# A change to a kernel

A Trainium2 kernel in raw Bass. Each change is traced through the code before it is run; then its result is given, and at the end why.

## The inputs

From the reference program:

~~~python
kernel_name = 'mk_macaron_d2_jaxref_r8_16f5ef'
~~~

The reference program's inputs, by name, type and shape:

~~~text
L0_attn_x: float32 [2, 2048, 128]
L0_attn_ln_w: float32 [128]
L0_attn_ln_b: float32 [128]
L0_attn_in_proj_w: float32 [772, 128]
L0_attn_conv_w: float32 [512, 4]
L0_attn_conv_b: float32 [512]
L0_attn_dt_bias: float32 [4]
L0_attn_A_log: float32 [4]
L0_attn_D: float32 [4]
L0_attn_norm_w: float32 [256]
L0_attn_out_proj_w: float32 [128, 256]
L0_ffn_weight: float32 [128, 128]
L0_ffn_gate_w: float32 [8, 128]
L0_ffn_lora_U: float32 [8, 16, 128]
L0_ffn_lora_V: float32 [8, 128, 16]
L1_attn_Wq: float32 [128, 128]
L1_attn_bq: float32 [128]
L1_attn_Wk: float32 [128, 128]
L1_attn_bk: float32 [128]
L1_attn_Wv: float32 [128, 128]
L1_attn_bv: float32 [128]
L1_attn_Wp: float32 [128, 128]
L1_attn_bp: float32 [128]
L1_ffn_gate_w: float32 [8, 128]
L1_ffn_experts_gate_up: float32 [8, 352, 128]
L1_ffn_experts_down: float32 [8, 128, 176]
L1_ffn_shared_gate_w: float32 [352, 128]
L1_ffn_shared_up_w: float32 [352, 128]
L1_ffn_shared_down_w: float32 [128, 352]
L1_ffn_shared_expert_gate_w: float32 [1, 128]
~~~

## The kernel

This version passes the check below. Parts that the changes do not touch are left out, as marked.

~~~python
from contextlib import ExitStack
from itertools import accumulate
import numpy as np
import concourse.bass as bass
import concourse.mybir as mybir
from concourse.alu_op_type import AluOpType as ALU
ACT = mybir.ActivationFunctionType
F32 = mybir.dt.float32
BF16 = mybir.dt.bfloat16
U32 = mybir.dt.uint32
I32 = mybir.dt.int32
AX = mybir.AxisListType
P = 128
BATCH, SEQ, DM = 2, 2048, 128
TILES_PER_BLOCK = 4
T4 = range(TILES_PER_BLOCK)
BT = TILES_PER_BLOCK * P
NBLK = BATCH * SEQ // BT
BLK_PER_BATCH = SEQ // BT
E0, RANK = 8, 16
UG = E0 * RANK + E0
HEADS, HDIM, DSTATE, DCONV = 4, 64, 128, 4
DINNER = HEADS * HDIM
XBC_CHUNKS = (DINNER + 2 * DSTATE) // P
# ... lines 25 to 30 stand in the diff
SCH = 3
SCW = -(-ISHARED // (2 * SCH)) * 2
GATES = E1 + 1
GB = 2
NGROUP = NBLK // GB
NT = GB * TILES_PER_BLOCK
# ... lines 37 to 46 left out
PROJ_W = (XBC_CHUNKS * P, DINNER + HEADS, XBC_CHUNKS * DCONV, XBC_CHUNKS, 1, 1)
SCAN_W = (HEADS, HEADS, HEADS, DINNER // P, DINNER // P * DM, P, P)
GATES_W = (E1, GATES, E1 * E1, NT, MAXT, SCH * SCW, SCH * SCW, SCH * DM)
ATTN_W = (AHEADS, QKV, QKV, DM, DM)
EPS = 1e-5
ATANH = [2.0 / (2 * k + 1) for k in range(8)]
STEP = 26.1
# ... lines 54 to 59 stand in the diff
SORTED_AT = 10.8
PAIR_AT = 25.3
PACE = 3.12
COMBINED_AT = 14.9
KV_AT = 73.0
SECOND_AT = [189.0, 216.0, 233.0, 282.0, 336.0, 338.0, 462.0, 452.0]
# ... lines 66 to 71 stand in the diff
SECOND = [FIRST[7] + t for t in SECOND_AT]
GATED = [t + GATED_AT for t in FINISH] + [t + GATED_AGAIN_AT for t in SECOND]
SORTED = [GATED[GB * g + GB - 1] + SORTED_AT for g in range(ROUNDS * NGROUP)]
PAIR = [[SORTED[g] + PAIR_AT + PACE * k for k in range(PAIRS)] for g in range(ROUNDS * NGROUP)]
COMBINED = [PAIR[i // GB][-1] + COMBINED_AT + 10.0 * (i % GB) for i in range(ROUNDS * NBLK)]
# ... lines 77 to 86 stand in the diff
sx0 sx1 sx2 sx3 e_tr e_xT e_gu e_silu e_h e_trh e_hT e_down e_y sy0 sy1 sy2 sy3 gather0 gather1 c_add store
k_var k_rstd k_shift k_xn k_turn k_xT k_qkv k_bias k_sub k_exp k_k k_q k_ctx k_ctxsum k_cm
# ... lines 89 to 101 left out
    def up(self, name, by=1, late=None):
        self.step[name] = by
        self.times[name].append(self.now + (late or (self.late if by == 1 else TRANSFER)))
        return self.sems[name], by
# ... lines 106 to 130 left out
    def wait_ge(self, name, value):
        if value > self.seen.get(name, 0):
            self.seen[name] = value
            assert self.signals.when(name, value) is not None or name == "const", (name, value)
            self.engine.wait_ge(self.signals.sems[name], value)
class Bank:
    def __init__(self, tile):
        self.tile, self.freed = tile, ("const", 0)
class Two:
    def __init__(self, tile, banks):
        self.tile, self.banks = tile, banks
    def frees(self, name, value):
        for bank in self.banks:
            bank.freed = (name, value)
class Banks:
    def __init__(self, psum, signals):
        self.psum, self.signals, self.held = psum, signals, {}
        self.banks = [Bank(psum[:, n, :]) for n in range(8)]
    def free(self, n, begin=0.0):
        freed = [self.signals.when(*k.freed) for k in self.banks]
        spans = [(freed[k:k + n], k) for k in range(9 - n)]
        return sorted((max(*span, begin), -k if n == 1 else k) for span, k in spans if None not in span)
    def take(self, key):
        self.held[key] = self.banks[-self.free(1, self.signals.since)[0][1]]
        return self.held[key]
# ... lines 156 to 159 left out
    def tile(self, *key):
        return self.held[key].tile
# ... lines 162 to 164 left out
        before = {}
# ... lines 166 to 195 left out
        self.piece, self.before, self.done = piece, before, -1
# ... lines 197 to 205 left out
        self.banks = [(1 if name == "bank" else 2, n) for name, n in needs if name in ("bank", "two")]
# ... lines 207 to 225 left out
def build(nc, d, out):
    with ExitStack() as ctx:
        def sb(name, shape, dt=F32):
            return ctx.enter_context(nc.sbuf_tensor(name, shape, dt))
        def ring(name, shape, n=2, dt=F32):
            return [sb(f"{name}{i}", shape, dt) for i in range(n)]
        def turned(tiles):
            return [t[:, :, :].rearrange("p j c -> p (j c)") for t in tiles]
        S = Signals({name: ctx.enter_context(nc.semaphore(name)) for name in SEMAPHORES})
        xs = sb("xs", [P, NBLK * TILES_PER_BLOCK, DM])
        ones = sb("ones", [P, P])
# ... lines 237 to 243 left out
        w_ffn0 = sb("w_ffn0", [P, sum(FFN0_W)])
        ident, w0, ug0, v0 = views(w_ffn0, *FFN0_W)
        w_proj = sb("w_proj", [P, sum(PROJ_W)])
        xbc_w, zdt_w, conv_w, conv_b, ln_w, ln_b = views(w_proj, *PROJ_W)
        conv_w = rows_of(conv_w, XBC_CHUNKS)
        w_scan = sb("w_scan", [P, sum(SCAN_W)])
        dt_bias, a_log, d_skip, norm_w, out_w, tri_incl, tri_strict = views(w_scan, *SCAN_W)
        out_w = rows_of(out_w, DINNER // P)
        w_gates = sb("w_gates", [P, sum(GATES_W)])
        first_key, gate1, below, tile_start, slot_tile, sg_w, su_w, sd_w = views(w_gates, *GATES_W)
        below, sd_w = rows_of(below, E1), rows_of(sd_w, SCH)
        w_attn = sb("w_attn", [P, sum(ATTN_W)])
        head_mask, qkv_w, qkv_b, p_w, p_b = views(w_attn, *ATTN_W)
        a_exp = sb("a_exp", [P, HEADS])
        gu_w = sb("gu_w", [P, E1 * 2 * IEXP])
        d_w = sb("d_w", [IHALF, E1 * 2 * DM])
        banks = Banks(ctx.enter_context(nc.psum_tensor("psum", [P, 8, 512], F32)), S)
        LNW = 4 * 6 + 4 * 2 + 4 + 4 + 4
        f0_ln = ring("f0_ln", [P, LNW])
        f0_xn = ring("f0_xn", [P, 4, DM])
        f0_xT = turned(f0_xn)
        f0_ex = ring("f0_ex", [P, 2, 2, E0])
        f0_gg = ring("f0_gg", [P, 2, 2, E0])
        f0_mx = ring("f0_mx", [P, 3, 2, 2])
# ... lines 268 to 275 stand in the diff
        m_g = ring("m_g", [P, 4, DINNER])
        m_dt = ring("m_dt", [P, 11, 4 * HEADS])
        m_ex = ring("m_ex", [P, 3, 4 * HEADS])
        m_rs = ring("m_rs", [P, 3, 4])
        m_seg = ring("m_seg", [P, HEADS, P])
        m_et = m_seg
        m_ch = ring("m_ch", [P, 10 * P], CHUNKS)
# ... lines 283 to 311 left out
        k_xT = turned(k_xn)
        k_qkv = ring("k_qkv", [P, 4, VW])
        k_st = sb("k_st", [P, 3, 4 * 2 * AHEADS])
# ... lines 315 to 320 stand in the diff
        o_oT = turned(o_o)
        sorted_x = [nc.dram_tensor(f"sorted_x{i}", [MAXT * P, DM], F32, kind="Internal").ap() for i in range(2)]
        sorted_y = [nc.dram_tensor(f"sorted_y{i}", [MAXT * P, DM], F32, kind="Internal").ap() for i in range(2)]
        x_tiles = d["x"].rearrange("(t p) c -> p t c", p=P)
# ... lines 325 to 332 left out
        def per_head(ap):
            return ap.unsqueeze(2).broadcast_to([P, HEADS, HDIM])
# ... lines 335 to 337 left out
        def m_ln_parts(t):
            two = lambda a: t[:, a:a + 8].rearrange("p (k j) -> p k j", k=2)
# ... lines 340 to 345 stand in the diff
                on.wait_ge("const", 3)
                for _ in range(int(S.filled - FILLED * late / FILLER)):
                    e.matmul(bank.tile[:, 0:P], ones[:, :], ones[:, :], start=True, stop=True)
                S.filled = 0
# ... lines 350 to 353 left out
            def ffn0(i):
                T, _, b = FFN0[i]
                s = i % 2
                yield T + 4.0, 0.43, ("bank", 1), ("w_ffn0", 16), ("f0_xn", i + 1)
                bank = banks.take(("f0_x", i))
                on.wait_ge(*bank.freed)
                keep_busy(bank)
                on.wait_ge("w_ffn0", 16)
                on.wait_ge("f0_xn", i + 1)
                transposes(bank, lambda j: f0_xn[s][:, j, :]).then_inc(*S.up("f0_turn"))
                bank.freed = ("f0_xT", i + 1)
                yield T + 5.5, 0.93, ("two", 1), ("f0_xT", i + 1)
                two = banks.take_two(("f0_ug", i))
                on.wait_ge(*two.banks[0].freed)
                on.wait_ge(*two.banks[1].freed)
                keep_busy(two.banks[1])
                on.wait_ge("f0_xT", i + 1)
                for j in T4:
                    last = e.matmul(two.banks[j // 2].tile[:, (j % 2) * UG:(j % 2 + 1) * UG], f0_xT[s][:, j * P:(j + 1) * P],
                                    ug0[:, :], start=True, stop=True)
                last.then_inc(*S.up("f0_ug"))
                two.frees("f0_tg", i + 1)
                yield T + 10.0, 0.44, ("bank", 1), ("f0_tg", i + 1)
                bank = banks.take(("f0_tg", i))
                on.wait_ge(*bank.freed)
                keep_busy(bank)
                on.wait_ge("f0_tg", i + 1)
                transposes(bank, lambda j: f0_tg[s][:, j, :]).then_inc(*S.up("f0_tgT"))
                bank.freed = ("f0_tT", i + 1)
                yield T + 11.5, 1.78, ("bank", 1), ("f0_tT", i + 1)
                bank = banks.take(("f0_out", i))
                on.wait_ge(*bank.freed)
                keep_busy(bank)
                on.wait_ge("f0_tT", i + 1)
                for j in T4:
                    o = bank.tile[:, j * P:(j + 1) * P]
                    e.matmul(o, f0_xT[s][:, j * P:(j + 1) * P], w0[:, :], start=True, stop=False)
                    last = e.matmul(o, f0_tT[s][:, j * P:(j + 1) * P], v0[:, :], start=False, stop=True)
                last.then_inc(*S.up("f0_out"))
                bank.freed = ("f0_res", i + 1)
                yield None
            def mamba(b):
                T, s, first = MAMBA[b], b % 2, b % BLK_PER_BATCH == 0
                xT, cv, dtt = m_xT[s], m_cv[s], m_dt[s]
                dt3 = dtt[:, :, :].rearrange("p k (j h) -> p k j h", h=HEADS)
                yield T + 8.0, 0.44, ("bank", 1), ("m_xn", b + 1)
                bank = banks.take(("m_x", b))
                on.wait_ge(*bank.freed)
                keep_busy(bank)
                on.wait_ge("m_xn", b + 1)
                transposes(bank, lambda j: m_xb[s][:, j, :]).then_inc(*S.up("m_turn"))
                bank.freed = ("m_xT", b + 1)
                for j in T4:
                    yield T + 9.5 + j * 0.6, 0.43, ("bank", 1), ("m_z", 4 * b + j), ("w_proj", 16), ("m_xT", b + 1), ("m_out", b - 1), ("m_gated", 4 * b - 4)
                    bank = banks.take(("m_z", 4 * b + j))
                    on.wait_ge(*bank.freed)
                    keep_busy(bank)
                    on.wait_ge("w_proj", 16)
                    on.wait_ge("m_xT", b + 1)
# ... lines 413 to 425 stand in the diff
                keep_busy(bank)
                on.wait_ge("w_scan", 16)
                on.wait_ge("const", 3)
                on.wait_ge("m_dta", b + 1)
                n = 4 * HEADS
                e.matmul(bank.tile[:, 0:n], tri_incl[:, :], dtt[:, 9, :], start=True, stop=True)
                e.matmul(bank.tile[:, n:2 * n], tri_strict[:, :], dtt[:, 9, :], start=True, stop=True)
                e.matmul(bank.tile[:, 2 * n:3 * n], ones[:, :], dtt[:, 9, :],
                         start=True, stop=True).then_inc(*S.up("m_sums"))
                bank.freed = ("m_exps", b + 1)
                yield None
            def chunk(b, j):
                s, first = b % 2, b % BLK_PER_BATCH == 0
                cv = m_cv[s]
# ... lines 440 to 455 stand in the diff
                bank = banks.take(("m_D", k))
                on.wait_ge(*bank.freed)
                on.wait_ge("m_seg", k + 1)
                e.matmul(bank.tile[:, :], tri_strict[:, :], m_seg[k % 2][:, :, :].rearrange("p h t -> p (h t)"),
                         start=True, stop=True).then_inc(*S.up("m_D"))
                bank.freed = ("m_decay", k + 1)
                yield t + 4.0, 0.43, ("bank", 1), ("m_xds", k + 1)
# ... lines 463 to 465 left out
                on.wait_ge("m_xds", k + 1)
                e.matmul(bank.tile[:, 0:DINNER], ch[:, 2 * P:3 * P], ch[:, 6 * P:8 * P],
                         start=True, stop=True).then_inc(*S.up("m_S"))
# ... lines 469 to 478 left out
                on.wait_ge("m_M", k + 1)
                on.wait_ge("m_xdt", k + 1)
# ... lines 481 to 484 left out
                last.then_inc(*S.up("m_Y"))
                bank.freed = ("m_y", k + 1)
                yield None
            def finish(b):
                T, s = FINISH[b], b % 2
                for c in range(DINNER // P):
# ... lines 491 to 494 left out
                    on.wait_ge("m_gated", 4 * b + 4)
# ... lines 496 to 506 left out
                last.then_inc(*S.up("m_out"))
                bank.freed = ("m_res", b + 1)
                yield None
            def gates(i):
# ... lines 511 to 523 left out
                on.wait_ge("w_gates", 16)
# ... lines 525 to 555 left out
            def sort(g):
# ... lines 557 to 561 left out
                on.wait_ge("const", 8)
# ... lines 563 to 568 left out
            def experts(g, t):
# ... lines 570 to 579 left out
                on.wait_ge("w_experts", 16 * 2)
# ... lines 581 to 611 left out
            def attn_kv(b):
# ... lines 613 to 620 left out
                for j in T4:
# ... lines 622 to 625 left out
                    on.wait_ge("w_attn", 16)
# ... lines 627 to 634 left out
                on.wait_ge("const", 8)
# ... lines 636 to 642 left out
            def attn_out(b):
# ... lines 644 to 650 left out
                transposes(bank, lambda j: a_q[b % BLK_PER_BATCH][:, j, :]).then_inc(*S.up("o_turn"))
# ... lines 652 to 658 left out
                on.wait_ge("k_cm", b // BLK_PER_BATCH + 1)
# ... lines 660 to 687 left out
        def vector_program(e, on):
# ... lines 689 to 709 left out
                _, mv, _, rstd, shifted = ln_parts(t)
                e.scalar_tensor_tensor(shifted, mv[:, :, 0], -1.0, rstd, ALU.mult, ALU.mult).then_inc(*S.up(done))
# ... lines 712 to 722 stand in the diff
                on.wait_ge("f0_rstd", i + 1)
                shift(f0_ln[s], "f0_shift")
                yield T + 6.6, 0.4, ("f0_ug", i + 1)
                ex, mx, sm, rs, gg = f0_ex[s], f0_mx[s][:, 0, :, :], f0_mx[s][:, 1, :, :], f0_mx[s][:, 2, :, :], f0_gg[s]
                ug = banks.tile("f0_ug", i)[:, :, 0:2 * UG].rearrange("p k (j c) -> p k j c", c=UG)
                logits = ug[:, :, :, E0 * RANK:]
                wide = lambda ap: ap.unsqueeze(3).broadcast_to([P, 2, 2, E0])
                on.wait_ge("f0_ug", i + 1)
                own(e.tensor_reduce(mx, logits, AX.X, ALU.max))
                settled()
                e.tensor_tensor(ex[:, :, :, :], logits, wide(mx), ALU.subtract).then_inc(*S.up("f0_sub"))
                yield T + 7.5, 1.4, ("f0_exp", i + 1), ("f0_out", i - 1)
                on.wait_ge("f0_exp", i + 1)
                own(e.tensor_reduce(sm, ex[:, :, :, :], AX.X, ALU.add))
                settled()
                own(e.reciprocal(rs, sm))
                settled()
                own(e.scalar_tensor_tensor(gg[:, :, :, :], ex[:, :, :, :], 1.0 / RANK, wide(rs), ALU.mult, ALU.mult))
                settled()
                on.wait_ge("f0_out", i - 1)
                for k in range(2):
                    last = e.tensor_tensor(f0_tg[s][:, 2 * k:2 * k + 2, :].rearrange("p j (e r) -> p j e r", r=RANK),
                                           ug[:, k, :, 0:E0 * RANK].rearrange("p j (e r) -> p j e r", r=RANK),
                                           gg[:, k, :, :].unsqueeze(3).broadcast_to([P, 2, E0, RANK]), ALU.mult)
                last.then_inc(*S.up("f0_tg"))
                yield T + 13.0, 0.68, ("f0_out", i + 1)
                on.wait_ge("f0_out", i + 1)
                e.scalar_tensor_tensor(x, banks.tile("f0_out", i)[:, :].rearrange("p (j c) -> p j c", c=DM), 0.5, x,
                                       ALU.mult, ALU.add).then_inc(*S.up("f0_res"))
                yield None
            def mamba(b):
                T, s, first, x = MAMBA[b], b % 2, b % BLK_PER_BATCH == 0, blk(b)
                dtt, cv, g, ex = m_dt[s], m_cv[s], m_g[s], m_ex[s]
# ... lines 756 to 767 left out
                e.tensor_scalar(grown, rstd[:, 0, :], 1.0, None, ALU.add).then_inc(*S.up("m_shift"))
                for j in T4:
                    yield T + 11.0 + 0.6 * j, 0.16, ("m_dtraw", 4 * b + j), ("m_silu_z", 4 * b + j + 1), ("m_gated", 4 * b - 4), ("w_scan", 16)
                    on.wait_ge("w_scan", 16)
                    on.wait_ge("m_gated", 4 * b - 4)
# ... lines 773 to 797 left out
                own(e.scalar_tensor_tensor(row(8), row(0), 0.0, row(7), ALU.max, ALU.add))
                settled()
# ... lines 800 to 809 stand in the diff
                        v = e.scalar_tensor_tensor(cv[:, c, :], pre[:, tap:tap + BT], conv_w[:, c, tap:tap + 1], cv[:, c, :],
                                                   ALU.mult, ALU.add)
                        if tap < HALO - 1:
                            own(v)
                            settled()
                    v.then_inc(*S.up("m_conv"))
# ... lines 816 to 819 left out
            def chunk(b, j):
# ... lines 821 to 827 left out
                on.wait_ge("m_G", k + 1)
                e.tensor_tensor(gm, banks.tile("m_G", k)[:, 0:P], tri_incl[:, :], ALU.mult).then_inc(*S.up("m_gm"))
                yield t + 2.5, 0.82, ("m_decay", k + 1), ("m_gm", k + 1)
                on.wait_ge("m_decay", k + 1)
                on.wait_ge("m_gm", k + 1)
                e.tensor_tensor(et[:, :, :], et[:, :, :], gm.unsqueeze(1).broadcast_to([P, HEADS, P]),
                                ALU.mult).then_inc(*S.up("m_M"))
                yield t + 5.0, 0.42, ("m_S", k + 1), ("m_Y", k - 1), ("m_stateq", carried(k + 1))
                on.wait_ge("m_S", k + 1)
                on.wait_ge("m_Y", k - 1)
                if first and j == 0:
                    on.wait_ge("m_stateq", carried(k))
                    e.tensor_copy(new[:, :], banks.tile("m_S", k)[:, 0:DINNER]).then_inc(*S.up("m_state"))
                else:
                    on.wait_ge("m_stateq", carried(k + 1))
                    e.tensor_tensor(new[:, :], state_q[:, :], banks.tile("m_S", k)[:, 0:DINNER],
                                    ALU.add).then_inc(*S.up("m_state"))
                yield t + 6.0, 1.27, ("m_Y", k + 1), ("m_dx", k + 1)
                ybank = banks.tile("m_Y", k)
                on.wait_ge("m_Y", k + 1)
                on.wait_ge("m_dx", k + 1)
# ... lines 849 to 857 left out
            def finish(b):
                T, s, x = FINISH[b], b % 2, blk(b)
                yield T + 5.0, 1.15, ("m_out", b + 1), ("m_rrms", b + 1), ("m_sum", b + 1)
                on.wait_ge("m_out", b + 1)
# ... lines 862 to 864 left out
                    last = e.scalar_tensor_tensor(x[:, j, :], banks.tile("m_out", b)[:, j * P:(j + 1) * P],
                                                  m_rs[s][:, 2, j:j + 1], x[:, j, :], ALU.mult, ALU.add)
                last.then_inc(*S.up("m_res"))
                yield None
            def gates(i):
# ... lines 870 to 887 left out
                most, first, again = (g_s[s][:, k, :] for k in range(3))
# ... lines 889 to 892 left out
                on.wait_ge("w_gates", 16)
# ... lines 894 to 948 left out
            def sort(g):
# ... lines 950 to 955 left out
                on.wait_ge("const", 8)
# ... lines 957 to 1039 left out
            def attn_kv(b):
# ... lines 1041 to 1050 left out
                on.wait_ge("w_attn", 16)
# ... lines 1052 to 1076 left out
                on.wait_ge("o_addq", b - BLK_PER_BATCH + 1)
                on.wait_ge("o_turn", b - BLK_PER_BATCH + 1)
# ... lines 1079 to 1116 left out
            on.wait_ge("const", 1)
# ... lines 1118 to 1123 left out
        def scalar_program(e, on):
            def normalise(dst, src, t, done):
                _, _, _, rstd, shifted = ln_parts(t)
                for j in T4:
                    last = e.activation(dst[:, j, :], src[:, j, :], ACT.Identity, scale=rstd[:, j:j + 1],
                                        bias=shifted[:, j:j + 1])
                last.then_inc(*S.up(done))
            def copy(dst, src, done):
                e.activation(dst, src, ACT.Copy).then_inc(*S.up(done))
            def ffn0(i):
                T, _, b = FFN0[i]
                s = i % 2
                yield T + 3.0, 1.65, ("f0_shift", i + 1), ("f0_out", i - 1)
                on.wait_ge("f0_shift", i + 1)
                on.wait_ge("f0_out", i - 1)
                normalise(f0_xn[s], blk(b), f0_ln[s], "f0_xn")
                yield T + 4.7, 0.6, ("f0_turn", i + 1)
                on.wait_ge("f0_turn", i + 1)
                copy(f0_xT[s][:, :], banks.tile("f0_x", i)[:, :], "f0_xT")
                yield T + 7.2, 0.23, "exp", ("f0_sub", i + 1)
                on.wait_ge("f0_sub", i + 1)
                ex = f0_ex[s][:, :, :, :]
                e.activation(ex, ex, ACT.Exp).then_inc(*S.up("f0_exp"))
                yield T + 10.7, 0.6, ("f0_tgT", i + 1)
                on.wait_ge("f0_tgT", i + 1)
                copy(f0_tT[s][:, :], banks.tile("f0_tg", i)[:, :], "f0_tT")
                yield None
            def mamba(b):
# ... lines 1152 to 1167 stand in the diff
                    yield T + 10.2 + 0.6 * j, 0.38, "silu", ("m_silu_z", 4 * b + j), ("m_z", 4 * b + j + 1), ("m_out", b - 1)
# ... lines 1169 to 1177 stand in the diff
                    on.wait_ge("m_conv", k - 3)
                    on.wait_ge("m_halo_out", k - 3)
                    e.activation(pre[:, HALO:HALO + BT], bank[:, :], ACT.Copy)
                    on.wait_ge("m_Y", 4 * b - 4)
                    e.activation(cv[:, c, :], bank[:, :], ACT.Identity, scale=conv_w[:, c, HALO:HALO + 1],
                                 bias=conv_b[:, c:c + 1]).then_inc(*S.up("m_tap"))
                yield T + 23.2, 0.21, "exp", ("m_sums", b + 1), ("m_y", 4 * b - 4), ("m_stateq", carried(4 * b - 4))
                on.wait_ge("m_sums", b + 1)
                on.wait_ge("m_y", 4 * b - 4)
                on.wait_ge("m_stateq", carried(4 * b - 4))
                e.activation(ex[:, :, :], banks.tile("m_sums", b)[:, 0:12 * HEADS].rearrange("p (k n) -> p k n", k=3),
                             ACT.Exp).then_inc(*S.up("m_exps"))
                yield None
            def residual(b):
# ... lines 1192 to 1195 left out
                for j in T4:
                    last = e.activation(x[:, j, :], x[:, j, :], ACT.Identity, scale=grown[:, j:j + 1],
                                        bias=shifted[:, 0, j:j + 1])
                last.then_inc(*S.up("m_sum"))
                yield None
            def softplus(b):
                dtt = m_dt[b % 2]
                yield MAMBA[b] + 13.6, 0.21, "exp", ("m_neg", b + 1)
# ... lines 1204 to 1212 stand in the diff
            def chunk(b, j):
                s, g = b % 2, m_g[b % 2]
                t, k = CHUNK[b][j], 4 * b + j
                yield t + 1.0, 1.1, "exp", ("m_tr", k + 1), ("m_gated", k + 1 - CHUNKS), ("m_D", k + 1)
                on.wait_ge("m_tr", k + 1)
                on.wait_ge("m_gated", k + 1 - CHUNKS)
                copy(m_ch[k % CHUNKS][:, 0:3 * P], banks.tile("m_tr", k)[:, 0:3 * P], "m_xt")
                on.wait_ge("m_D", k + 1)
                e.activation(m_et[k % 2][:, :, :], banks.tile("m_D", k)[:, :].rearrange("p (h t) -> p h t", h=HEADS),
                             ACT.Exp).then_inc(*S.up("m_decay"))
                yield t + 10.0, 0.4, ("m_gated", k + 1), ("m_rrms", b - 1), ("m_res", b - 1), ("m_sq", k)
                on.wait_ge("m_gated", k + 1)
                on.wait_ge("m_rrms", b - 1)
                on.wait_ge("m_res", b - 1)
# ... lines 1227 to 1229 left out
            def finish(b):
                T, s = FINISH[b], b % 2
                for c in range(DINNER // P):
# ... lines 1233 to 1236 left out
                    e.activation(m_gT[s][:, c, :], banks.tile("m_gT", k)[:, :], ACT.Copy,
                                 scale=norm_w[:, c:c + 1]).then_inc(*S.up("m_gT"))
                yield None
            def gates(i):
# ... lines 1241 to 1257 left out
                e.activation(g_s[s][:, 6, :], logits[:, :, E1], ACT.Exp, scale=-1.0).then_inc(*S.up("g_sgexp"))
                e.activation(g_g[s][:, 0, :], g_g[s][:, 0, :], ACT.Exp).then_inc(*S.up("g_exp"))
                for c in range(SCH):
# ... lines 1261 to 1264 left out
                    e.activation(s_sg[s][0:SCW, c, :], banks.tile("s_gate", k)[0:SCW, :], ACT.Silu).then_inc(*S.up("s_silu"))
                yield None
            def experts(g, t):
# ... lines 1268 to 1276 left out
                e.activation(h, banks.tile("e_gu", k)[:, 0:m, 0:IEXP], ACT.Silu).then_inc(*S.up("e_silu"))
# ... lines 1278 to 1305 left out
            def decays():
                yield MAMBA[0] + 3.5, 0.1, "exp", ("w_scan", 16)
                on.wait_ge("w_scan", 16)
                e.activation(a_exp[:, :], a_log[:, :], ACT.Exp).then_inc(*S.up("a_exp"))
                yield None
            e.dma_start(w_ffn0[:, :], d["w_ffn0"]).then_inc(*S.up("w_ffn0", 16))
# ... lines 1312 to 1318 stand in the diff
                  + [attn_kv(b) for b in range(NBLK)] + [attn_out(b) for b in range(NBLK)])
        def gpsimd_program(e, on):
            def inverse_root(t, done):
                _, _, veps, rstd, _ = ln_parts(t)
                on.wait_ge("const", 1)
                e.tensor_tensor(rstd, veps, neghalf[:, :], ALU.pow).then_inc(*S.up(done))
            def ffn0(i):
                yield FFN0[i][0] + 2.0, 1.02, ("f0_var", i + 1)
                on.wait_ge("f0_var", i + 1)
                inverse_root(f0_ln[i % 2], "f0_rstd")
                yield None
            def mamba(b):
                T, s, first, x = MAMBA[b], b % 2, b % BLK_PER_BATCH == 0, blk(b)
                dtt, ex, g, rs = m_dt[s], m_ex[s], m_g[s], m_rs[s]
                _, veps, rstd, _, _ = m_ln_parts(m_ln[s])
                yield T + 2.0, 1.64, ("m_var", b + 1)
# ... lines 1335 to 1343 stand in the diff
                        e.memset(pre[:, 0:HALO], 0.0).then_inc(*S.up("m_halo_in"))
# ... lines 1345 to 1356 stand in the diff
                dtt, ex, g = m_dt[b % 2], m_ex[b % 2], m_g[b % 2]
                t, k = CHUNK[b][j], 4 * b + j
                hj = slice(j * HEADS, (j + 1) * HEADS)
                ch = m_ch[k % CHUNKS]
# ... lines 1361 to 1364 left out
                on.wait_ge("m_Y", k - 1)
                e.tensor_tensor(m_seg[k % 2][:, :, :], tri_incl[:, :].unsqueeze(1).broadcast_to([P, HEADS, P]),
                                dtt[:, 9, hj].unsqueeze(2).broadcast_to([P, HEADS, P]), ALU.mult).then_inc(*S.up("m_seg"))
                yield t + 1.5, 1.73, ("m_xt", k + 1), ("m_gated", k + 1 - CHUNKS), ("m_dtr", b + 1)
                on.wait_ge("m_xt", k + 1)
                on.wait_ge("m_gated", k + 1 - CHUNKS)
                e.tensor_tensor(heads(x_dt), xh, per_head(dtt[:, 8, hj]), ALU.mult).then_inc(*S.up("m_xdt"))
                on.wait_ge("m_dtr", b + 1)
                e.tensor_tensor(heads(x_dtr), xh, per_head(dtt[:, 10, hj]), ALU.mult).then_inc(*S.up("m_xds"))
                e.tensor_tensor(heads(x_d), xh, per_head(d_skip[:, :]), ALU.mult).then_inc(*S.up("m_dx"))
# ... lines 1375 to 1383 left out
                e.tensor_tensor(g[:, j, :], ch[:, 8 * P:10 * P], g[:, j, :], ALU.mult).then_inc(*S.up("m_gated"))
                yield None
            def finish(b):
# ... lines 1387 to 1389 left out
                on.wait_ge("m_res", b - 1)
# ... lines 1391 to 1455 left out
            def attn_out(b):
# ... lines 1457 to 1459 left out
                on.wait_ge("w_attn", 16)
                e.tensor_tensor(x, x, p_b[:, :].unsqueeze(1).broadcast_to([P, 4, DM]), ALU.add).then_inc(*S.up("o_bias"))
                yield T + 6.0, 1.23, ("o_div", b + 1)
                on.wait_ge("o_div", b + 1)
                e.tensor_tensor(o_o[0][:, :, :], o_o[0][:, :, :], a_q[b % BLK_PER_BATCH][:, :, :], ALU.add).then_inc(*S.up("o_addq"))
                yield None
            e.memset(neghalf[:, :], -0.5).then_inc(*S.up("const"))
            e.memset(zero, 0.0).then_inc(*S.up("const"))
            e.memset(ones[:, :], 1.0).then_inc(*S.up("const"))
            e.memset(ones_b[:, :], 1.0)
            for n in range(2):
                e.memset(r_any[n][:, NT * E1:], 0.0).then_inc(*S.up("const"))
                e.memset(k_qkv[n][:, :, QKV:VW], 1.0)
            e.memset(r_before[:, 0, 0:E1], 0.0).then_inc(*S.up("const"))
            e.memset(r_before[:, 1, 0:E1], 0.0).then_inc(*S.up("const"))
            def tri_cast():
                yield MAMBA[0] + 1.0, 0.55, ("w_scan", 16)
# ... lines 1477 to 1484 stand in the diff
                  + [attn_kv(b) for b in range(NBLK)] + [attn_out(b) for b in range(NBLK)])
        def sync_program(e, on):
            def issued(kilobytes):
                S.now += max(0.5, kilobytes / LOADED)
# ... lines 1489 to 1495 stand in the diff
            load_block(0)
# ... lines 1497 to 1502 stand in the diff
            for name, tile, kilobytes in (("gu_w", gu_w, 1408), ("d_w", d_w, 704)):
                issued(kilobytes)
                e.dma_start(tile[:, :], d[name]).then_inc(*S.up("w_experts", 16))
            load("w_attn", w_attn[:, :], 520)
            on.wait_ge("const", 2)
# ... lines 1508 to 1527 left out
            def store(b):
                t = b * TILES_PER_BLOCK
                yield COMBINED[NBLK + b] + 15.0, 0.0, ("c_add", NBLK + b + 1)
                on.wait_ge("c_add", NBLK + b + 1)
                e.dma_start(out_tiles[:, t:t + TILES_PER_BLOCK, :], blk(b)).then_inc(*S.up("store", 16))
# ... lines 1533 to 1539 left out
        Waits(nc.sync, S).wait_ge("store", 16 * NBLK)
def every_row(a):
    return np.broadcast_to(np.asarray(a, np.float32).reshape(1, -1), (P, np.size(a)))
def side_by_side(*arrays):
    return np.concatenate([np.asarray(a, np.float32).reshape(P, -1) for a in arrays], axis=1)
def kernel(**inputs):
# ... lines 1546 to 1549 left out
    conv = DINNER + 2 * DSTATE
# ... lines 1551 to 1555 left out
    u, x1 = np.arange(P), np.arange(E1)
    arrays = {
        "x": i["L0_attn_x"].reshape(-1, DM),
        "w_ffn0": side_by_side(
            np.eye(P), i["L0_ffn_weight"].T,
            np.concatenate([i["L0_ffn_lora_U"].reshape(-1, DM), i["L0_ffn_gate_w"]]).T,
            i["L0_ffn_lora_V"].transpose(0, 2, 1).reshape(-1, DM)),
        "w_proj": side_by_side(
# ... lines 1564 to 1569 stand in the diff
            u[:, None] <= u[None, :], u[:, None] > u[None, :]),
        "w_gates": side_by_side(
            every_row(E1 - x1), np.concatenate([i["L1_ffn_gate_w"], i["L1_ffn_shared_expert_gate_w"]]).T,
            every_row(x1[None, :] < x1[:, None]), every_row(P * np.arange(NT)), every_row(np.arange(MAXT)),
# ... lines 1574 to 1591 left out
~~~

## The check

Each version is built for the chip and then run in the instruction-level simulator with its race detector on. The run must end, and the outputs must be finite and agree with the reference within bounds. A version can fail by a data race, a semaphore race, a deadlock, NaN or inf, wrong values, a read of memory that it has not written, or a refusal by the build. The simulator fills memory that was never written with NaN and refuses most reads of bytes that still belong to an earlier tile. The race detector takes semaphore waits and drains, with what follows from them, as order. Queue order serves between TensorE's matmuls and transposes, except in the row-tile case below; on another engine it does not order a compute instruction's write after an earlier compute instruction's read, whatever the distance. It also counts as data races, when nothing orders them, two engines on one PSUM bank and 32-partition quadrant, reads included; two matmuls from different row tiles of one tiling mode into one bank and quadrant; and two Pool instructions in which different Q7 cores both read or both write the same 16 partitions, the cores being counted from each operand's start partition. A wait on an engine's compute instruction covers its earlier compute instructions. Most reads of SBUF or PSUM bytes last written under another tensor's name are refused, padding included.

## Change 1, to the kernel above

~~~diff
--- before.py
+++ after.py
@@ -25,6 +25,9 @@
 CH_B, CH_C = DINNER // P, DINNER // P + 1
 HALO = DCONV - 1
 CHUNKS = 3
+FOLDED = [(2, 3), ()]
+TAPPED = [tuple(c for c in range(XBC_CHUNKS) if c not in folded) for folded in FOLDED]
+SCALED = tuple(sorted(set(FOLDED[0]) | set(FOLDED[1])))
 E1, IEXP, ISHARED = 8, 176, 352
 TOPK = 2
 IHALF = IEXP // 2
@@ -54,6 +57,8 @@
 MAMBA_AT = 16.9
 CHUNK_AT = 29.6
 GAP = 6.0
+TAP_STEP = 2.2
+FOLD_AT = 13.0
 FINISH_AT = 11.7
 AGAIN = 3.36
 GATED_AT = 17.1
@@ -66,6 +71,8 @@
 GATED_AGAIN_AT = 40.9
 FIRST = [STEP * b for b in range(NBLK)]
 MAMBA = [t + MAMBA_AT for t in FIRST]
+TAPPED_BY = [sum(len(TAPPED[k // BLK_PER_BATCH]) for k in range(b)) for b in range(NBLK + 1)]
+FOLDED_BY = [XBC_CHUNKS * b - n for b, n in enumerate(TAPPED_BY)]
 CHUNK = [[t + CHUNK_AT + GAP * j for j in T4] for t in MAMBA]
 FINISH = [t[3] + FINISH_AT for t in CHUNK]
 FFN0 = sorted([(FIRST[b], 0, b) for b in range(NBLK)] + [(FINISH[b] + AGAIN, 1, b) for b in range(NBLK)])
@@ -77,10 +84,10 @@
 KV = [COMBINED[b] + KV_AT for b in range(4)] + [max(COMBINED[b] + KV_AT, SECOND[b - 4] + 16.0) for b in range(4, NBLK)]
 FFN0_AT = {(again, b): i for i, (_, again, b) in enumerate(FFN0)}
 SEMAPHORES = """
-x0 x1 x2 x3 x4 x5 x6 x7 w_ffn0 w_proj w_scan w_gates w_experts w_attn const a_exp
+x0 x1 x2 x3 x4 w_ffn0 w_proj w_scan w_gates w_experts w_attn const a_exp
 f0_var f0_rstd f0_shift f0_xn f0_turn f0_xT f0_ug f0_sub f0_exp f0_tg f0_tgT f0_tT f0_out f0_res
 m_var m_rstd m_shift m_xn m_sum m_turn m_xT m_z m_silu_z m_dtraw m_neg m_spexp m_dta m_sums m_exps m_dtr
-m_xbc m_tap m_halo_in m_halo_out m_conv m_cv m_seg m_tr m_G m_xt m_gm m_D m_decay m_xdt m_xds m_dx m_M m_S m_Y
+w_taps w_fold m_fold m_cvf m_xbc m_tap m_halo_in m_halo_out m_conv m_cv m_seg m_tr m_G m_xt m_gm m_D m_decay m_xdt m_xds m_dx m_M m_S m_Y
 m_state m_stateq m_y m_gated m_sq m_rrms m_gturn m_gT m_out m_res
 g_var g_rstd g_shift g_xn g_turn g_xT g_logits g_sub g_sgexp g_exp g_any g_weight s_gate s_up s_silu s_h s_down s_res
 r_before r_rank r_free r_slot r_expert zero0 zero1 scatter0 scatter1
@@ -268,8 +275,9 @@
         f0_tg = ring("f0_tg", [P, 4, DM])
         f0_tT = turned(f0_tg)
         m_ln = ring("m_ln", [P, LNW + 4 + 4 + 4 + 4])
-        m_xb = ring("m_xb", [P, 4, DM])
-        m_xT = turned(m_xb)
+        m_xh = ring("m_xh", [P, HALO + BT])
+        m_xb = [t[:, HALO:].rearrange("p (j c) -> p j c", j=4) for t in m_xh]
+        m_xT = [t[:, HALO:] for t in m_xh]
         m_halo = ring("m_halo", [P, XBC_CHUNKS, HALO])
         m_pre = ring("m_pre", [P, HALO + BT], XBC_CHUNKS)
         m_cv = ring("m_cv", [P, XBC_CHUNKS, BT])
@@ -315,6 +323,7 @@
         a_q = ring("a_q", [P, 4, DM], BLK_PER_BATCH)
         a_ctx = ring("a_ctx", [P, DM + 1])
         a_cm = ring("a_cm", [P, DM + AHEADS])
+        fold_w = {c: a_q[n] for n, c in enumerate(SCALED)}
         o_qT = sb("o_qT", [P, BT])
         o_di = ring("o_di", [P, 2, 2, AHEADS])
         o_o = ring("o_o", [P, 4, DM], 1)
@@ -340,6 +349,12 @@
             return t[:, 24:32].rearrange("p (j s) -> p j s", s=2), two(32), two(40), two(48), t[:, 56:60]
         def expert_loads(e):
             return 16 * (e // 4 + 1)
+        def x_loads(b):
+            return 16 if b < 4 else 16 * (NBLK - 4)
+        def kept(b):
+            return list(enumerate(TAPPED[b // BLK_PER_BATCH], TAPPED_BY[b]))
+        def folded(b):
+            return list(enumerate(FOLDED[b // BLK_PER_BATCH], FOLDED_BY[b]))
         def tensor_program(e, on):
             def keep_busy(bank):
                 late = max(0.0, S.when(*bank.freed) - S.since)
@@ -413,13 +428,24 @@
                     e.matmul(bank.tile[:, 0:DINNER + HEADS], xT[:, j * P:(j + 1) * P], zdt_w[:, :],
                              start=True, stop=True).then_inc(*S.up("m_z"))
                     bank.freed = ("m_dtraw", 4 * b + j + 1)
-                for c in range(XBC_CHUNKS):
-                    yield T + 12.0 + 2.2 * c, 0.86, ("bank", 1), ("m_xbc", 4 * b + c), ("m_Y", 4 * b - 4), ("m_conv", 4 * b + c - 3)
-                    bank = banks.take(("m_xbc", 4 * b + c))
+                for n, (k, c) in enumerate(kept(b)):
+                    yield T + 12.0 + TAP_STEP * n, 0.86, ("bank", 1), ("m_xbc", k), ("m_Y", 4 * b - 4), ("m_conv", k - 3)
+                    bank = banks.take(("m_xbc", k))
                     on.wait_ge(*bank.freed)
                     e.matmul(bank.tile[:, :], xbc_w[:, c * P:(c + 1) * P], xT[:, :],
                              start=True, stop=True).then_inc(*S.up("m_xbc"))
-                    bank.freed = ("m_tap", 4 * b + c + 1)
+                    bank.freed = ("m_tap", k + 1)
+                for n, (k, c) in enumerate(folded(b)):
+                    yield T + FOLD_AT + 3.6 * n, 3.43, ("bank", 1), ("w_fold", len(SCALED)), ("m_fold", k), ("m_cvf", k - 1)
+                    bank = banks.take(("m_fold", k))
+                    on.wait_ge(*bank.freed)
+                    keep_busy(bank)
+                    on.wait_ge("w_fold", len(SCALED))
+                    for tap in range(DCONV):
+                        last = e.matmul(bank.tile[:, :], fold_w[c][:, tap, :], m_xh[s][:, tap:tap + BT],
+                                        start=(tap == 0), stop=(tap == DCONV - 1))
+                    last.then_inc(*S.up("m_fold"))
+                    bank.freed = ("m_cvf", k + 1)
                 yield T + 20.0, 0.66, ("bank", 1), ("m_y", 4 * b - 4), ("w_scan", 16), ("const", 3), ("m_dta", b + 1)
                 bank = banks.take(("m_sums", b))
                 on.wait_ge(*bank.freed)
@@ -440,16 +466,19 @@
                 t, k = CHUNK[b][j], 4 * b + j
                 tok = slice(j * P, (j + 1) * P)
                 ch = m_ch[k % CHUNKS]
-                yield t, 1.4, ("bank", 3), ("m_gated", k + 1 - CHUNKS), ("m_cv", 4 * b + 3), ("m_cv", 4 * b + 4), ("m_seg", k + 1)
+                yield (t, 1.4, ("bank", 3), ("m_gated", k + 1 - CHUNKS), ("m_cv", TAPPED_BY[b + 1]), ("m_cvf", FOLDED_BY[b + 1]),
+                       ("m_seg", k + 1))
                 bank = banks.take(("m_tr", k))
                 on.wait_ge(*bank.freed)
                 keep_busy(bank)
-                on.wait_ge("m_cv", 4 * b + 3)
+                on.wait_ge("m_cv", TAPPED_BY[b + 1] - (CH_C in TAPPED[b // BLK_PER_BATCH]))
+                on.wait_ge("m_cvf", FOLDED_BY[b + 1] - (CH_C in FOLDED[b // BLK_PER_BATCH]))
                 transposes(bank, lambda c: cv[:, c, tok], 3).then_inc(*S.up("m_tr"))
                 bank.freed = ("m_xt", k + 1)
                 bank = banks.take(("m_G", k))
                 on.wait_ge(*bank.freed)
-                on.wait_ge("m_cv", 4 * b + 4)
+                on.wait_ge("m_cv", TAPPED_BY[b + 1])
+                on.wait_ge("m_cvf", FOLDED_BY[b + 1])
                 e.matmul(bank.tile[:, 0:P], cv[:, CH_B, tok], cv[:, CH_C, tok],
                          start=True, stop=True).then_inc(*S.up("m_G"))
                 bank.freed = ("m_gm", k + 1)
@@ -712,11 +741,11 @@
             def ffn0(i):
                 T, again, b = FFN0[i]
                 x, s = blk(b), i % 2
-                yield T, 1.48, ("m_res", b + 1) if again else (f"x{b}", 16), ("f0_xn", i - 1)
+                yield T, 1.48, ("m_res", b + 1) if again else (f"x{min(b, 4)}", x_loads(b)), ("f0_xn", i - 1)
                 if again:
                     on.wait_ge("m_res", b + 1)
                 else:
-                    on.wait_ge(f"x{b}", 16)
+                    on.wait_ge(f"x{min(b, 4)}", x_loads(b))
                 on.wait_ge("f0_xn", i - 1)
                 variances(x, f0_ln[s], "f0_var")
                 yield T + 2.8, 0.2, ("f0_rstd", i + 1)
@@ -800,10 +829,9 @@
                 on.wait_ge("a_exp", 1)
                 e.scalar_tensor_tensor(dt3[:, 9, :, :], dt3[:, 8, :, :], -1.0, a_exp[:, :].unsqueeze(1).broadcast_to([P, 4, HEADS]),
                                        ALU.mult, ALU.mult).then_inc(*S.up("m_dta"))
-                for c in range(XBC_CHUNKS):
-                    k = 4 * b + c
-                    yield T + 15.0 + 2.2 * c, 2.5, ("m_conv", k), ("m_tap", k + 1), ("m_halo_in", k + 1)
-                    pre = m_pre[c]
+                for n, (k, c) in enumerate(kept(b)):
+                    yield T + 15.0 + TAP_STEP * n, 2.5, ("m_conv", k), ("m_tap", k + 1), ("m_halo_in", k + 1)
+                    pre = m_pre[k % 4]
                     on.wait_ge("m_tap", k + 1)
                     on.wait_ge("m_halo_in", k + 1)
                     for tap in range(HALO):
@@ -1152,16 +1180,24 @@
                 T, s, x = MAMBA[b], b % 2, blk(b)
                 dtt, cv, g, ex = m_dt[s], m_cv[s], m_g[s], m_ex[s]
                 _, _, rstd, shifted, _ = m_ln_parts(m_ln[s])
-                yield T + 3.0, 1.65, ("m_shift", b + 1), ("m_xbc", 4 * b - 4)
+                yield T + 3.0, 1.65, ("m_shift", b + 1), ("m_xbc", TAPPED_BY[max(b - 1, 0)]), ("m_fold", FOLDED_BY[max(b - 1, 0)])
                 on.wait_ge("m_shift", b + 1)
-                on.wait_ge("m_xbc", 4 * b - 4)
+                on.wait_ge("m_xbc", TAPPED_BY[max(b - 1, 0)])
+                on.wait_ge("m_fold", FOLDED_BY[max(b - 1, 0)])
                 for j in T4:
                     last = e.activation(m_xb[s][:, j, :], x[:, j, :], ACT.Identity, scale=rstd[:, 1, j:j + 1],
                                         bias=shifted[:, 1, j:j + 1])
                 last.then_inc(*S.up("m_xn"))
-                yield T + 8.7, 0.78, ("w_proj", 16), ("m_turn", b + 1), ("m_out", b - 1)
+                yield (T + 8.7, 1.0, ("w_proj", 16), ("m_turn", b + 1), ("m_out", b - 1), ("const", 3), ("m_fold", FOLDED_BY[b]))
                 on.wait_ge("w_proj", 16)
                 on.wait_ge("m_turn", b + 1)
+                on.wait_ge("m_fold", FOLDED_BY[b])
+                if FOLDED[b // BLK_PER_BATCH] and b % BLK_PER_BATCH == 0:
+                    on.wait_ge("const", 3)
+                    e.activation(m_xh[s][:, 0:HALO], ones[:, 0:HALO], ACT.Copy, scale=0.0)
+                if FOLDED[b // BLK_PER_BATCH] and b % BLK_PER_BATCH < BLK_PER_BATCH - 1:
+                    e.activation(m_xh[1 - s][:, 0:HALO], banks.tile("m_x", b)[:, BT - HALO:], ACT.Identity, scale=ln_w[:, 0:1],
+                                 bias=ln_b[:, 0:1])
                 e.activation(m_xT[s][:, :], banks.tile("m_x", b)[:, :], ACT.Identity, scale=ln_w[:, 0:1],
                              bias=ln_b[:, 0:1]).then_inc(*S.up("m_xT"))
                 for j in T4:
@@ -1169,9 +1205,9 @@
                     on.wait_ge("m_out", b - 1)
                     on.wait_ge("m_z", 4 * b + j + 1)
                     e.activation(g[:, j, :], banks.tile("m_z", 4 * b + j)[:, 0:DINNER], ACT.Silu).then_inc(*S.up("m_silu_z"))
-                for c in range(XBC_CHUNKS):
-                    k, pre = 4 * b + c, m_pre[c]
-                    yield (T + 12.5 + 2.2 * c, 1.3, ("m_tap", k), ("m_xbc", k + 1), ("m_conv", k - 3), ("m_halo_out", k - 3),
+                for n, (k, c) in enumerate(kept(b)):
+                    pre = m_pre[k % 4]
+                    yield (T + 12.5 + TAP_STEP * n, 1.3, ("m_tap", k), ("m_xbc", k + 1), ("m_conv", k - 3), ("m_halo_out", k - 3),
                            ("m_Y", 4 * b - 4))
                     bank = banks.tile("m_xbc", k)
                     on.wait_ge("m_xbc", k + 1)
@@ -1204,9 +1240,16 @@
                 on.wait_ge("m_neg", b + 1)
                 e.activation(dtt[:, 2, :], dtt[:, 1, :], ACT.Exp).then_inc(*S.up("m_spexp"))
                 yield None
-            def conv(b, c):
-                cv, k = m_cv[b % 2], 4 * b + c
-                yield MAMBA[b] + (17.5 + 2.2 * c if c < 3 else 23.0), 0.63, "silu", ("m_conv", k + 1)
+            def folds(b, k, c):
+                cv = m_cv[b % 2]
+                yield MAMBA[b] + 17.0, 0.7, "silu", ("m_fold", k + 1), ("m_Y", 4 * b - 4)
+                on.wait_ge("m_fold", k + 1)
+                on.wait_ge("m_Y", 4 * b - 4)
+                e.activation(cv[:, c, :], banks.tile("m_fold", k)[:, :], ACT.Silu, bias=conv_b[:, c:c + 1]).then_inc(*S.up("m_cvf"))
+                yield None
+            def conv(b, n, k, c):
+                cv = m_cv[b % 2]
+                yield MAMBA[b] + (17.5 + TAP_STEP * n if n < 3 else 23.0), 0.63, "silu", ("m_conv", k + 1)
                 on.wait_ge("m_conv", k + 1)
                 e.activation(cv[:, c, :], cv[:, c, :], ACT.Silu).then_inc(*S.up("m_cv"))
                 yield None
@@ -1312,7 +1355,8 @@
             e.dma_start(w_proj[:, :], d["w_proj"]).then_inc(*S.up("w_proj", 16))
             return ([decays()] + [ffn0(i) for i in range(len(FFN0))] + [mamba(b) for b in range(NBLK)]
                   + [residual(b) for b in range(NBLK)] + [softplus(b) for b in range(NBLK)]
-                  + [conv(b, c) for b in range(NBLK) for c in range(XBC_CHUNKS)]
+                  + [conv(b, n, k, c) for b in range(NBLK) for n, (k, c) in enumerate(kept(b))]
+                  + [folds(b, k, c) for b in range(NBLK) for k, c in folded(b)]
                   + [chunk(b, j) for b in range(NBLK) for j in T4] + [finish(b) for b in range(NBLK)]
                   + [gates(i) for i in range(ROUNDS * NBLK)]
                   + [experts(g, t) for g in range(ROUNDS * NGROUP) for t in range(PAIRS)]
@@ -1335,9 +1379,9 @@
                 on.wait_ge("m_var", b + 1)
                 on.wait_ge("const", 1)
                 e.tensor_tensor(rstd, veps, neghalf[:, :].unsqueeze(1).broadcast_to([P, 2, 4]), ALU.pow).then_inc(*S.up("m_rstd"))
-                for c in range(XBC_CHUNKS):
-                    k, pre = 4 * b + c, m_pre[c]
-                    yield T + 11.5 + 2.2 * c, 0.19, ("m_halo_in", k), ("m_conv", k - 3), ("m_halo_out", k - 3)
+                for n, (k, c) in enumerate(kept(b)):
+                    pre = m_pre[k % 4]
+                    yield T + 11.5 + TAP_STEP * n, 0.19, ("m_halo_in", k), ("m_conv", k - 3), ("m_halo_out", k - 3)
                     on.wait_ge("m_conv", k - 3)
                     on.wait_ge("m_halo_out", k - 3)
                     if first:
@@ -1345,12 +1389,11 @@
                     else:
                         e.tensor_copy(pre[:, 0:HALO], m_halo[(b + 1) % 2][:, c, :]).then_inc(*S.up("m_halo_in"))
                 yield None
-            def halo(b, c):
-                k = 4 * b + c
-                yield MAMBA[b] + 14.5 + 2.2 * c, 0.19, ("m_tap", k + 1), ("m_halo_in", k + 1)
+            def halo(b, n, k, c):
+                yield MAMBA[b] + 14.5 + TAP_STEP * n, 0.19, ("m_tap", k + 1), ("m_halo_in", k + 1)
                 on.wait_ge("m_tap", k + 1)
                 on.wait_ge("m_halo_in", k + 1)
-                e.tensor_copy(m_halo[b % 2][:, c, :], m_pre[c][:, BT:BT + HALO]).then_inc(*S.up("m_halo_out"))
+                e.tensor_copy(m_halo[b % 2][:, c, :], m_pre[k % 4][:, BT:BT + HALO]).then_inc(*S.up("m_halo_out"))
                 yield None
             def chunk(b, j):
                 first = b % BLK_PER_BATCH == 0
@@ -1477,8 +1520,17 @@
                 on.wait_ge("w_scan", 16)
                 e.tensor_copy(tri_b[:, :], tri_incl[:, :]).then_inc(*S.up("const"))
                 yield None
-            return ([tri_cast()] + [ffn0(i) for i in range(len(FFN0))] + [mamba(b) for b in range(NBLK)]
-                  + [halo(b, c) for b in range(NBLK) for c in range(XBC_CHUNKS)]
+            def taps():
+                for c in SCALED:
+                    yield MAMBA[0] + 2.0, 1.15, ("w_proj", 16), ("w_taps", 16 * len(SCALED))
+                    on.wait_ge("w_proj", 16)
+                    on.wait_ge("w_taps", 16 * len(SCALED))
+                    e.tensor_tensor(fold_w[c][:, :, :], fold_w[c][:, :, :],
+                                    xbc_w[:, c * P:(c + 1) * P].unsqueeze(1).broadcast_to([P, DCONV, P]),
+                                    ALU.mult).then_inc(*S.up("w_fold"))
+                yield None
+            return ([tri_cast(), taps()] + [ffn0(i) for i in range(len(FFN0))] + [mamba(b) for b in range(NBLK)]
+                  + [halo(b, n, k, c) for b in range(NBLK) for n, (k, c) in enumerate(kept(b))]
                   + [chunk(b, j) for b in range(NBLK) for j in T4] + [finish(b) for b in range(NBLK)]
                   + [gates(i) for i in range(ROUNDS * NBLK)] + [scatter(g) for g in range(ROUNDS * NGROUP)]
                   + [combine(i) for i in range(ROUNDS * NBLK)]
@@ -1489,7 +1541,7 @@
             def load_block(b):
                 t = b * TILES_PER_BLOCK
                 issued(256)
-                e.dma_start(xs[:, t:t + TILES_PER_BLOCK, :], x_tiles[:, t:t + TILES_PER_BLOCK, :]).then_inc(*S.up(f"x{b}", 16))
+                e.dma_start(xs[:, t:t + TILES_PER_BLOCK, :], x_tiles[:, t:t + TILES_PER_BLOCK, :]).then_inc(*S.up(f"x{min(b, 4)}", 16))
             def load(name, tile, kilobytes):
                 issued(kilobytes)
                 e.dma_start(tile, d[name]).then_inc(*S.up(name, 16))
@@ -1497,6 +1549,9 @@
             load_block(1)
             load("w_scan", w_scan[:, :], 270)
             load_block(2)
+            for n, c in enumerate(SCALED):
+                issued(256)
+                e.dma_start(fold_w[c][:, :, :], d["taps"][:, n, :, :]).then_inc(*S.up("w_taps", 16))
             load("w_gates", w_gates[:, :], 610)
             for b in range(3, NBLK):
                 load_block(b)
@@ -1564,6 +1619,8 @@
             in_proj[DINNER:DINNER + conv].T, np.concatenate([in_proj[:DINNER], in_proj[DINNER + conv:]]).T,
             i["L0_attn_conv_w"].reshape(XBC_CHUNKS, P, DCONV).transpose(1, 0, 2),
             i["L0_attn_conv_b"].reshape(XBC_CHUNKS, P).T, i["L0_attn_ln_w"], i["L0_attn_ln_b"]),
+        "taps": every_row(i["L0_attn_conv_w"].reshape(XBC_CHUNKS, P, DCONV)[list(SCALED)].transpose(0, 2, 1)).reshape(
+            P, len(SCALED), DCONV, P),
         "w_scan": side_by_side(
             every_row(i["L0_attn_dt_bias"]), every_row(i["L0_attn_A_log"]), every_row(i["L0_attn_D"]),
             i["L0_attn_norm_w"].reshape(-1, P).T, i["L0_attn_out_proj_w"].T.reshape(-1, P, DM).transpose(1, 0, 2),
~~~

### Trace

1. The diff, in order.
   - Constants: `FOLDED=[(2,3),()]`, so `TAPPED=[(0,1),(0,1,2,3)]` and `SCALED=(2,3)`. `TAPPED_BY=[0,2,4,6,8,12,16,20,24]`, `FOLDED_BY=[0,2,4,6,8,8,8,8,8]`.
   - Semaphores: x5 to x7 go; w_taps, w_fold, m_fold and m_cvf come.
   - SBUF: `m_xh` [128,515] replaces `m_xb`; `fold_w` is an alias of `a_q[0]` and `a_q[1]`.
   - TensorE: tapped loop renumbered, fold matmuls added, m_tr and m_G waits changed.
   - Vector: x waits, tapped loop with `m_pre[k % 4]`.
   - Scalar: waits before the m_xb write, halo columns of m_xh, `folds`, `conv`.
   - GpSimd: halo loops renumbered, `taps` added.
   - Sync: shared x4, two taps loads. Host: the "taps" array.

2. Can the shared x4 release a block early? Blocks 4 to 7 each add 16, and every use waits `x_loads(b)` = 64. Only all four complete transfers give 64. The Trainium skill's DMA page warns about intermediate counts on a shared semaphore; none is waited on. The two w_taps loads are likewise waited at 32. The printed names plus a net growth of one stay below the 256 on the core, of which some are reserved.

3. Fold arithmetic. The host array is (2,128,4) transposed to [n, tap, channel], repeated on every row and reshaped to [128,2,4,128]; each DMA source is [128,4,128], as is `a_q[n]`. `taps()` multiplies by `xbc_w` columns c*128 onward, broadcast over taps. The matmul has K = model dim, M = channel, N = 512, with rhs columns tap..tap+511 of 515. Tap 3 starts at column 3, the current token. Four fp32 matmuls fill one bank exactly, with start only on tap 0 and after any filler matmuls. `folds` adds `conv_b` before Silu. The values match the convolution.

4. Who writes m_xh columns 0:3? At b=0, scalar writes `ones * 0.0` after const 3, which is the third memset, `ones`. At b=0,1,2 it writes `m_xh[1-s]` from columns 509:512 of the m_x bank, with the same LN affine as m_xT. At b=3 and later nothing needs it. Fold b reads them after the z matmuls of that block waited `m_xT` b+1, and that increment follows the halo writes on scalar, including those from block b-1. The bank is freed only by m_xT, after both reads.

5. Can the new halo write hit a reader? At b=2, `m_xh[1]` was read by fold block 1; scalar waits `m_fold` FOLDED_BY[2]=4, which covers it. At b=1, `m_xh[0]` was read by block 0; the wait is 2. Z and xbc reads of that buffer touch only columns 3 onward.

6. Main-region reuse: writing m_xb for b=2 waits m_xbc TAPPED_BY[1]=2 and m_fold 2, all of block 0. For b=5 it waits 8 and 8, block 3; for b=6 it waits m_xbc 12, block 4. The z matmuls precede those on TensorE, where matmuls complete in program order per the Trainium skill's TensorE page. `m_xb` and `m_xT` remain views of one tensor, so no name mismatch arises.

7. m_pre by k%4: k's previous owner is k-4, and vector's last read plus the halo copy are covered by m_conv and m_halo_out at k-3. For k=4 both waits ask for 1; for k=8, 5; for k=23, 20. Correct across the batch boundary.

8. Is m_halo still ordered? Formerly the previous block's same chunk was k-4, so `m_halo_out` k-3 covered the read after write. In batch 0 it is now k-2. At b=1, k=2, `e.tensor_copy(pre[:, 0:HALO], m_halo[0][:, 0, :])` waits `m_halo_out` -1, hence nothing. It reads what halo(0) wrote, also on GpSimd, so another chain is needed.

9. Following that chain with planned times: halo(0) stands at 31.4 and 33.6, halo_in(1) at 54.5. GpSimd issues m_rstd for block 1 at 45.0, after halo(0). Vector's m_shift 2 waits it, scalar's m_xn 2 at 46.0 waits m_shift, and scalar's m_xt 1 at 47.5 follows m_xn. GpSimd's chunk(0,0) second piece, at 48.0, waits `m_xt` 1, before 54.5. A wait on an engine's compute instruction covers its earlier compute instructions, so halo(0) is covered. A second path is ffn0(2): `f0_var` 3 at 54.2 comes from vector after m_shift 2.

10. A middle trip, b=2, k=4: halo(1) is at 57.5; GpSimd's chunk(0,3) gating, near 72, depends through m_seg, m_D, m_M and m_y on later GpSimd work, before halo_in at 80.6. For b=5, k=12, the same chunk is k-4 again and the direct wait 9 covers it. The reverse hazard, halo(b) over the read by halo_in(b-1), closes with `m_halo_in` k+1. The read in step 8 thus rests on planned order rather than on its own wait. The planner's selection lines are left out.

11. The a_q alias. DMA writes are covered by w_taps 32, GpSimd's in-place product by w_fold 2 before TensorE reads. The last fold read is m_fold 8, near 95.2+16.6=112. The first attention piece is planned past COMBINED[0]+73, beyond 200. Its q values come through a TensorE matmul in a bank, and a wait on that matmul covers earlier fold matmuls. The exact writing line is left out, but q cannot exist without that TensorE result.

12. cv: `folds` waits m_Y 4b-4, every chunk of block b-2, before overwriting. For b=0, m_tr waits m_cv 2 and m_cvf 1, chunks 0, 1 and 2; m_G waits m_cvf 2. For b=3 they are 8, 7 and 8. For b=4, m_tr needs m_cv 11 and m_G 12, with m_cvf 8. The two folds share planned time 17.0, but fold matmuls end near 16.4 and 20.0, so increments should keep k order.

13. Cycles: fold 0 needs the taps product and a bank; its bank returns through m_cvf, which needs only m_fold and an older m_Y. Scalar's m_fold FOLDED_BY[b] concerns the preceding block. m_sums follows folds of its own block only. No circle. SBUF grows by 24 bytes before padding; the new GpSimd operands are all SBUF fp32, and only TensorE and scalar touch the new PSUM bank, in turn.

14. Weighing: arithmetic, counts and buffer reuse close. The riskiest access is the block 1 `m_halo` read, whose own wait became void; GpSimd's wait on `m_xt` 1, after scalar's m_xn 2 and thus m_rstd 2, closes it in planned order. The forecast is a pass, with a data race on m_halo as the main residual risk.

Verdict before the run: it passes the check (chance of passing: 77 in 100).

### Result

The version read memory that it had not written, or went out of bounds.

~~~text
RuntimeError: Attempt to read data for sbuf tensor m_halo0 (id: 35) accessed memory that's uninitialized
~~~

## Trying a fix

Step 8 names the fault: the message's `m_halo0` is `m_halo[0]`, which block 1 reads at k=2 and 3 on the void waits -1 and 0. Step 9's planned order enforces nothing. The read needs the previous block's same-chunk count, `TAPPED_BY[b - 1] + n + 1`, in planner and engine.

~~~diff
--- before.py
+++ after.py
@@ -1382,7 +1382,8 @@
                 for n, (k, c) in enumerate(kept(b)):
                     pre = m_pre[k % 4]
-                    yield T + 11.5 + TAP_STEP * n, 0.19, ("m_halo_in", k), ("m_conv", k - 3), ("m_halo_out", k - 3)
+                    saved = k - 3 if first else TAPPED_BY[b - 1] + n + 1
+                    yield T + 11.5 + TAP_STEP * n, 0.19, ("m_halo_in", k), ("m_conv", k - 3), ("m_halo_out", saved)
                     on.wait_ge("m_conv", k - 3)
-                    on.wait_ge("m_halo_out", k - 3)
+                    on.wait_ge("m_halo_out", saved)
                     if first:
                         e.memset(pre[:, 0:HALO], 0.0).then_inc(*S.up("m_halo_in"))
~~~

Block 1 now waits for counts 1 and 2, so both `halo` copies of block 0 must precede its reads. Block 5 keeps 9 to 12. The new count is never below k - 3, so `m_pre` reuse stays covered. No cycle arises, since `halo(0)` needs only block 0's taps and halo inputs. A shifted plan or a fault in the folded path, hidden until now, remains the risk; a pass is likelier than not. Chance of passing: 80 in 100.

The patched version passed the check.

The run confirms that waiting for the previous block's copy cures the fault; the patched version was not run on a chip. The forecast's "both `halo` copies of block 0 must precede its reads" is too strong: the first read waits for count 1 only, the second for 2. Given up is placing a halo input ahead of its copy. That a count names the copy of the same chunk still rests on the copies being placed in the order of `k`, which the planner's left-out lines decide. `halo` itself could also carry `("m_halo_out", k)`, which would fix the copies' order; no run tested that.

## Why change 1 failed

A wait stated as an offset in `k` means "same chunk, previous block" only while that distance is four. Before the change `k` was at least 4 in block 1, so `k - 3` was exactly the count of the copy of the same chunk. Folding makes the distance two in the first batch.

The conditions in `yield` also decide when a piece may be placed, so the void term left both placement and order free. A chip (not run) issuing the read first would feed stale SBUF bytes into the first three positions of block 1's convolution: real harm, by the code's data flow.

The trace in hindsight. Step 8 found the right read and the void wait: "waits `m_halo_out` -1, hence nothing". Step 9 then closed it with "Following that chain with planned times: halo(0) stands at 31.4". It assumed that `halo(0)` is issued before block 1's `m_rstd` because its planned time is smaller. Its `m_xt` and `f0_var` paths cover only GpSimd instructions issued before that `m_rstd`, so they fail if the copy comes later.

The printed code shows separate generators. `halo` needs `m_tap` and `m_halo_in`, while the read after `m_rstd` needs only earlier `m_halo_in` counts and two void terms. No printed condition puts the copy first. The planner's choice between the two stands in left-out lines; that the read came first is inferred from the message.

Step 10 repeated this for block 2, where the guard at `k` = 4 is 1 but 3 is needed, and noted that the order rested on planning; step 14 still called the block 1 read closed. Block 3 has the same gap: at `k` = 6 the guard is 3 and 5 is needed. The patched version removes all three. Uninitialized data, not only a race, was the outcome to rank.

To carry over. When a change alters how many pieces a block has, recompute every wait offset that stood for "same chunk, previous block", in both `yield` and `wait_ge`. Do not replace a void dependency by planned times of separate generators.
